# A change to a kernel

A Trainium2 kernel in raw Bass. Each change is traced through the code before it is run; then its result is given, and at the end why.

## The inputs

From the reference program:

~~~python
kernel_name = 'mk_gnn_preln_d1_gnn_r8_7dddfc'
_drawn_inputs = setup_inputs
def setup_inputs(seed: int=0):
    np.random.seed(seed)
    _w = jnp.asarray
    def _rec_inputs():
        import jax
        import jax.numpy as jnp
        _gk = jax.random.key(seed)
        x = -0.0003713 + 1 * jax.random.normal(jax.random.fold_in(_gk, 1), (6250, 256), jnp.float32)
        _s = jax.random.randint(jax.random.fold_in(_gk, 2), (50000,), 0, 6250, jnp.int32)
        _d = jax.random.randint(jax.random.fold_in(_gk, 3), (50000,), 0, 6250, jnp.int32)
        _loop = jnp.arange(6250, dtype=jnp.int32)
        src = jnp.concatenate([_s, _d, _loop])
        dst = jnp.concatenate([_d, _s, _loop])
        _o = jnp.argsort(dst, stable=True)
        src = src[_o]
        dst = dst[_o]
        return (x, src, dst)
    x, src, dst = _rec_inputs()
    def _L0_gnn_setup():
        import jax, jax.numpy as jnp
        import numpy as np
        N, E, D, K, L = (6250, 200000, 256, 4, 2)
        TAU = 1.0
        def _scatter_mean(src, row, num_segments):
            sums = jax.ops.segment_sum(src, row, num_segments=num_segments)
            cnt = jax.ops.segment_sum(jnp.ones((src.shape[0],), dtype=src.dtype), row, num_segments=num_segments)
            return sums / jnp.maximum(cnt, 1.0)[:, None]
        key = jax.random.key(seed)
        k1, k2, k3, k4, k5 = jax.random.split(key, 5)
        x = jax.random.normal(k1, (N, D), dtype=jnp.float32)
        edge_index = jax.random.randint(k2, (2, E), 0, N, dtype=jnp.int64)
        lim_w = float(np.sqrt(6.0 / (2 * D + D)))
        W = jax.random.uniform(k3, (L, K, 2 * D, D), minval=-lim_w, maxval=lim_w, dtype=jnp.float32)
        lim_e = float(np.sqrt(1.0 / D))
        envW = jax.random.uniform(k4, (L, D, K), minval=-lim_e, maxval=lim_e, dtype=jnp.float32)
        envb = jax.random.uniform(k5, (L, K), minval=-lim_e, maxval=lim_e, dtype=jnp.float32)
        return {'x': x, 'edge_index': edge_index, 'W': W, 'envW': envW, 'envb': envb}
    _L0_gnn_all = _L0_gnn_setup()
    _L0_gnn_in = {k: v for k, v in _L0_gnn_all.items() if k in ('W', 'envW', 'envb')}
    del _L0_gnn_all
    return {'x': x, 'src': src, 'dst': dst, 'L0_gnn_W': _L0_gnn_in['W'], 'L0_gnn_envW': _L0_gnn_in['envW'], 'L0_gnn_envb': _L0_gnn_in['envb']}
def setup_inputs(seed=0):
    import zlib
    import numpy as np
    out = dict(_drawn_inputs(seed))
    spreads = {}
    factors = {'L0_gnn_envb': 4.672}
    for name, (base, spread) in spreads.items():
        noise = np.random.default_rng([zlib.crc32(name.encode()), seed]).standard_normal(out[name].shape)
        drawn = base * np.exp(spread * noise) if base else spread * noise
        out[name] = jnp.asarray(drawn.astype(out[name].dtype))
    for name, factor in factors.items():
        out[name] = (out[name] * factor).astype(out[name].dtype)
    return out
~~~

## The kernel

This version passes the check below. Parts that the changes do not touch are left out, as marked.

~~~python
from contextlib import ExitStack
import concourse.bass as bass
from concourse import mybir
P = 128
ALU = mybir.AluOpType
ACT = mybir.ActivationFunctionType
AX = mybir.AxisListType
F32 = mybir.dt.float32
BF16 = mybir.dt.bfloat16
F16 = mybir.dt.float16
F32R = mybir.dt.float32r
I32 = mybir.dt.int32
# ... lines 13 to 17 left out
UT = 2
RU = 12
LOAD = 7
PER_ROUND = 2
WIN = 5
PAIRS_IN = (7, 6)
# ... lines 24 to 26 left out
LO_BITS = 15
HIGH_BITS = -(1 << 12)
STAGE = 4
def gnn_kernel(nc, x, src, dst, W, envW, envb, out):
    N, D = x.shape
    E = src.shape[0]
# ... lines 33 to 35 left out
    NB = -(-N // P)
    TAIL = N - (NB - 1) * P
    R = (NB - 1) // (PER_ROUND + 1)
    SPARSE = R * PER_ROUND + 1
    DENSE = R
    R_ALL = (NB - 1) // PER_ROUND
    assert SPARSE + DENSE == NB and L == 2 and TAIL < P
    assert R_ALL * PER_ROUND + 1 == NB
    U = -(-E // (P * UT * RU)) * RU
    TURNS_ALL = U // RU
    TILES = U * UT
    PAIRS = TILES // 2
    STREAM = (NB - 1) * (U - 1) + U
# ... lines 49 to 51 left out
    XG = -(-NB // LOAD)
    HALF = K * D // 2
    assert PAIRS <= HALF
    WPB = -(-P // WIN)
    WPAIRS = WPB // 2
    WINS = DENSE * WPB
    WC = next(c for c in range(1, 99) if DENSE % c == 0 and WINS // c <= P)
    WP = WINS // WC
    KEYS = NB * WIN
    assert WPB % 2 == 0 and sum(PAIRS_IN) == WPAIRS and len(PAIRS_IN) == PER_ROUND and 2 * KEYS <= 512
    assert WINS <= HALF and E >= P
    DIV = 1024 // WIN + 1
    assert all((b * DIV) >> 10 == b // WIN for b in range(P))
    ROW = 2 * D + 2
# ... lines 66 to 71 left out
    BP = 0
    DM = NB + 1
    RR = DM + R_ALL + 2
    TT = RR + 1
    PN = TT + 1
# ... lines 77 to 81 left out
    def sem(name):
        return ctx.enter_context(nc.semaphore(name))
    def take(eng, s, n=1):
        eng.wait_ge(s, n)
        eng.sem_inc(s, -n)
    with ctx:
        zp_dram = [nc.dram_tensor(f"zp{l}_dram", (NB * P, 2 * D), F32).ap() for l in range(L)]
        a_dram = nc.dram_tensor("a_dram", (DENSE, P, NB * P), U8).ap()
        src_dram = nc.dram_tensor("src_dram", (P, TILES), I32).ap()
        zp = sb("zp", [P, NB, ROW], F32R)
# ... lines 92 to 98 left out
        key_w = sb("key_w", [P, WINS], F16)
        lo_w = sb("lo_w", [P, WINS], F16)
# ... lines 101 to 103 left out
        plan = sb("plan", [1, PN], I32)
# ... lines 105 to 116 left out
        mix = sb("mix", [P, D])
        z_out = sb("z_out", [P, D])
        parts = sb("parts", [P, 2 * D])
        x_in = parts[:, 0:D]
        nodes = sb("nodes", [P, P])
        flag = sb("flag", [1, 4])
        turns_f = sb("turns_f", [1, 4])
        round_no = sb("round_no", [1, R_ALL + 2])
        agg_ps = psum("agg_ps", [P, 2, 512])
        turn_ps = psum("turn_ps", [P, 2, DC, P])
        lg_ps = psum("lg_ps", [P, 512])
        mix_ps = [psum(f"mix{i}_ps", [P, HALF]) for i in range(2)]
        win_ps = [psum(f"win{i}_ps", [P, 512]) for i in range(2)]
# ... lines 130 to 133 left out
        s_w = [sem(f"weights{l}_loaded") for l in range(L)]
        s_x = [sem(f"x{g}_loaded") for g in range(XG)]
        s_pad = sem("pads_written")
# ... lines 137 to 142 stand in the diff
        s_moved = sem("turned_edges_moved")
        s_srcst = sem("turned_src_stored")
        s_cmp = sem("firsts_compared")
# ... lines 146 to 152 left out
        s_wturn = sem("window_edges_turned")
# ... lines 154 to 156 left out
        s_aggr = sem("x_mean_var_ready")
        s_std = sem("x_std_ready")
        s_norm = sem("norm_terms_ready")
# ... lines 160 to 165 stand in the diff
        s_gath = [[sem(f"unit{k}_gathered{l}") for k in range(RU)] for l in range(L)]
        s_idx = [[sem(f"idx_staged{l}_{h}") for h in range(2)] for l in range(L)]
        s_landed = [sem(f"units_landed{l}") for l in range(L)]
        s_free = [sem(f"units_free{l}") for l in range(L)]
        s_ones = sem("ring_ones_written")
# ... lines 171 to 175 left out
        s_win = [sem(f"window_pair{p}_summed") for p in range(2)]
        s_wfree = [sem(f"window_pair{p}_free") for p in range(2)]
# ... lines 178 to 204 left out
        s_zload = [sem(f"z1_parts{g}_loaded") for g in range(XG)]
# ... lines 206 to 214 left out
        with edge_ctx:
# ... lines 216 to 229 left out
            XB = 4
            xs = ed("xs", [P, XB, LOAD, D])
            src_t = ed("src_t", [P, TILES], I32)
            block_end = ed("block_end", [P, NB])
            win_edge = ed("win_edge", [P, DENSE, WPB])
            win_base = parts[:, 0:WINS]
# ... lines 236 to 244 left out
            cf = mean[0:1, 0:NB + 2]
            turn_row = turn_ps[0:1, :, :, :].rearrange("o a c n -> o (a c n)")[:, 0:WINS]
            all_lo = z_out[0:1, P:P + NB]
            lohi = turned_m[0:1, :, 0:NB]
            lohi2 = mix[0:1, 0:2 * NB].rearrange("o (h n) -> o h n", h=2)
            ints = turned_z[0:1, :, 0:NB].bitcast(I32)
# ... lines 251 to 255 left out
            high = [spare[:, i * LOAD * D:(i + 1) * LOAD * D].rearrange("p (t d) -> p t d", d=D) for i in range(2)]
# ... lines 257 to 286 left out
            def xrange(g):
                return g * LOAD, min((g + 1) * LOAD, NB)
            def value(t):
                return rows_of(t // LOAD)[:, t % LOAD, :]
            with nc.Block() as block:
                @block.sync
                def _(sp):
                    def load_x(g):
                        a, b = xrange(g)
                        full = b - 1 if b == NB else b
                        if b == NB:
                            sp.dma_start(rows_of(g)[0:TAIL, b - 1 - a, :], x[(NB - 1) * P:N, :]).then_inc(s_x[g], 16)
                        if full > a:
                            sp.dma_start(rows_of(g)[:, 0:full - a, :], x[a * P:full * P, :].rearrange(
                                "(t p) d -> p t d", p=P)).then_inc(s_x[g], 16)
                    sp.wait_ge(s_pad, 1)
                    load_edges(sp, src_i, src, 0, s_src)
                    for g in range(3):
                        load_x(g)
                    sp.wait_ge(s_pad, 2)
                    load_edges(sp, dst_i, dst, 0, s_dst)
                    sp.wait_ge(s_pad, 3)
                    load_edges(sp, nxt_i, dst, 1, s_nxt)
                    sp.dma_start(envb_sb[0:1, :, :], envb.rearrange("(o l) k -> o l k", o=1)).then_inc(s_env, 16)
                    for l in range(L):
                        with nc.allow_non_contiguous_dma(reason="16-byte rows, once"):
                            sp.dma_start(envw_sb[:, l, :, :], envW[l].rearrange(
                                "(c p) k -> p c k", p=P)).then_inc(s_env, 16)
                    load_x(XB - 1)
                    for g in range(XG):
                        a, b = xrange(g)
# ... lines 318 to 328 stand in the diff
                    nc.gpsimd.memset(src_i[:, last, :], 0).then_inc(s_pad, 1)
                    nc.gpsimd.memset(dst_i[:, last, :], NO_NODE).then_inc(s_pad, 1)
                    nc.gpsimd.memset(ident[:], 0.0).then_inc(s_pool0, 1)
# ... lines 332 to 343 left out
                    nc.gpsimd.iota(win_edge[:], pattern=[[P, DENSE], [WIN, WPB]], base=SPARSE * P, channel_multiplier=0,
                                   allow_small_or_imprecise_dtypes=True).then_inc(s_const, 1)
                    count_up(win_base, KEYS, WINS, SPARSE * WPB * KEYS).then_inc(s_const, 1)
                    count_up(all_lo, U - 1, NB, 0).then_inc(s_const, 1)
                    count_up(round_no[:], 1, R_ALL + 2, 0).then_inc(s_const, 1)
                    nc.gpsimd.memset(zp[:, :, 2 * D:].bitcast(F32), 1.0).then_inc(s_const, 1)
                    count_up(key16[:], 1, KEYS, 0).then_inc(s_const, 1)
# ... lines 351 to 361 left out
                def _(dve):
                    def settle(ins):
                        ins.then_inc(s_vec, 1)
                        take(dve, s_vec)
                    def row_stats(g):
                        a, b = xrange(g)
# ... lines 368 to 373 left out
                    def row_norms(g):
                        a, b = xrange(g)
# ... lines 376 to 378 left out
                        nc.vector.scalar_tensor_tensor(out=nbias[:, a:b], in0=mv[:, a:b, 0], scalar=-1.0,
                                                       in1=rstd[:, a:b], op0=ALU.mult,
                                                       op1=ALU.mult).then_inc(s_norm, 1)
                    def take_high(g):
                        a, b = xrange(g)
                        what = rows_of(g)[:, 0:b - a, :]
                        if g >= 2:
                            dve.wait_ge(s_highst, g - 1)
                            dve.wait_ge(s_low, g - 1)
# ... lines 388 to 393 stand in the diff
                        nc.vector.tensor_tensor(zp[:, a:b, D:2 * D], rows_of(g)[:, 0:b - a, :], high[g % 2][:, 0:b - a, :],
                                                ALU.subtract).then_inc(s_low, 1)
                    def compare_firsts():
# ... lines 397 to 400 left out
                        for c in range(CH):
                            for h in range(2):
                                nc.vector.tensor_scalar(compared[:, c, h, :].rearrange("p (a b) -> p a b", b=WPB),
                                                        win_edge[0:PR, :, :],
                                                        dst_f[:, c, h * P:h * P + 1], None,
                                                        ALU.is_gt).then_inc(s_cmp, 1)
                    def window_starts():
                        dve.wait_ge(s_thr, 1)
                        settle(nc.vector.tensor_scalar(start_f[:], win_ps[0][0:WP, 0:WC], -1.0, 0.0, ALU.add, ALU.max))
                        settle(nc.vector.tensor_scalar(start_f[:], start_f[:], float(P), float(E - P), ALU.mult,
                                                       ALU.min))
                        nc.vector.tensor_copy(thr[:], win_ps[1][0:WP, 0:WC])
# ... lines 413 to 422 left out
                    def window_edges():
                        dve.wait_ge(s_winld, 2 * 16 * WC)
                        nc.vector.tensor_copy(win_f[0][:], win_src[:]).then_inc(s_winf, 1)
                        nc.vector.tensor_copy(win_f[1][:], win_dst[:]).then_inc(s_winf, 1)
                    def compare_blocks():
                        for c in range(CH):
                            nc.vector.tensor_scalar(dst_f[:, c, 0:NB], block_end[0:PR, :], dst_f[:, c, 0:1], None,
                                                    ALU.is_gt).then_inc(s_cmp2, 1)
                    def move_turned(i):
                        table, h = (src_t, dst_t)[i // 2], i % 2
                        dve.wait_ge(s_turned, i + 1)
                        to = table[:, 0:TILES].rearrange("p (v h) -> p v h", h=2)[:, :, h]
                        if i < 2:
                            nc.vector.tensor_copy(to, mix_ps[h][:, 0:PAIRS]).then_inc(s_moved, 1)
                        else:
                            nc.vector.tensor_scalar(to, mix_ps[h][:, 0:PAIRS], float(FAR), None,
                                                    ALU.min).then_inc(s_moved, 1)
                    def sum_falls():
                        dve.wait_ge(s_nxt, edge_dmas(1))
                        dve.wait_ge(s_turned, 2)
                        settle(nc.vector.tensor_tensor(fall, dst_i, nxt_i, ALU.is_gt))
                        settle(nc.vector.reduce_sum(falls[:, 0:1], fall, AX.XY))
# ... lines 445 to 475 stand in the diff
                    move_turned(1)
                    dve.wait_ge(s_moved, 2)
                    nc.vector.tensor_copy(gather_idx[:], src_t[:, 0:SLOTS])
                    for g in range(XG):
# ... lines 480 to 485 left out
                        if g == ROWS_AT - 1:
                            compare_firsts()
                        if g == ROWS_AT:
# ... lines 489 to 504 stand in the diff
                    def roots(g):
                        a, b = xrange(g)
                        act.wait_ge(s_aggr, b)
                        nc.scalar.activation(std[:, a:b], mv[:, a:b, 1], ACT.Sqrt, bias=eps[:, 0:1]).then_inc(s_std, 1)
                    def place_high(g):
                        a, b = xrange(g)
                        act.wait_ge(s_high, g + 1)
                        nc.scalar.activation(zp[:, a:b, 0:D], high[g % 2][:, 0:b - a, :], ACT.Copy).then_inc(s_highst, 1)
                    nc.scalar.activation(warm[:], eps[0:1, :], ACT.Sqrt)
                    roots(0)
                    for g in range(XG):
                        a, b = xrange(g)
                        act.wait_ge(s_norm, 2 * g + 2)
# ... lines 518 to 524 stand in the diff
                    place_high(XG - 1)
                @block.tensor
                def _(pe):
                    pe.wait_ge(s_const, CONSTS)
                    def turn_edges(i):
                        edges, h = (src_f, dst_f)[i // 2], i % 2
                        pe.wait_ge((s_srcf, s_dstf)[i // 2], 1)
                        if i >= 2:
                            pe.wait_ge(s_moved, i - 1)
# ... lines 534 to 542 left out
                    for c in range(WC):
                        for i in range(CH):
                            for h in range(2):
                                pe.matmul(win_ps[0][0:WP, c:c + 1], compared[:, i, h, of_block(c)],
# ... lines 547 to 557 left out
                    for i in range(2):
                        pe.wait_ge(s_winf, i + 1)
                        for c in range(WC):
                            mm = pe.transpose(win_ps[i][:, of_block(c)], win_f[i][:, c, :], ident[0:WP, 0:WP])
                    mm.then_inc(s_wturn, 1)
                    counts = lg_ps[0:1, 0:NB + 2]
# ... lines 564 to 569 left out
                    pe.wait_ge(s_moved, 4)
# ... lines 571 to 574 left out
        def mb(name, shape, dt=F32):
            return main_ctx.enter_context(nc.sbuf_tensor(name, shape, dt))
        STRAIGHT, PLACES = 9, 10
        EARLY = 8
        with main_ctx:
            ring = mb("ring", [P, RU, UT, ROW], F32R)
# ... lines 581 to 587 stand in the diff
            def turns_of(eng):
                units = eng.value_load(plan[0:1, TT:TT + 1], min_val=2 * RU, max_val=STREAM + RU - 1)
                return nc.s_assert_within(eng.snap(units // RU), 2, -(-STREAM // RU),
                                          skip_runtime_bounds_check_because="units + RU - 1 over RU")
            def sparse_block(eng, r, i):
                return nc.s_assert_within(eng.snap(r * PER_ROUND + i), 0, NB - 1,
                                          skip_runtime_bounds_check_because="rounds * blocks_per_round < NB")
            def dense_block(eng, dn):
                return eng.snap(dn + SPARSE)
            def table_no(value):
                return nc.s_assert_within(value, 0, DENSE - 1, skip_runtime_bounds_check_because="loaded so")
            def dense_no(eng, r):
                return eng.value_load(plan[0:1, bass.ds(r + DM, 1)], min_val=0, max_val=DENSE - 1)
            def units_of(eng, blk):
                packed = eng.value_load(plan[0:1, bass.ds(blk + BP, 1)], min_val=1 << LO_BITS,
                                        max_val=(STREAM << LO_BITS) + STREAM)
                lo = nc.s_assert_within(eng.snap(packed % (1 << LO_BITS)), 0, STREAM - 1,
                                        skip_runtime_bounds_check_because="packed so")
                hi = nc.s_assert_within(eng.snap(packed >> LO_BITS), 1, STREAM,
                                        skip_runtime_bounds_check_because="packed so")
                return lo, hi
            def unit_no(u):
                return nc.s_assert_within(u, 0, STREAM - 1,
                                          skip_runtime_bounds_check_because="lo <= unit < hi <= stream")
            SPARSE_BANK, DENSE_BANK = 0, 1
            PAIR_FROM = [sum(PAIRS_IN[:g]) for g in range(PER_ROUND + 1)]
            def reload_rows(eng, g):
                a, b = xrange(g)
                eng.dma_start(zp[:, a:b, 0:2 * D].bitcast(F32), zp_dram[1][a * P:b * P, :].rearrange(
                    "(t p) d -> p t d", p=P)).then_inc(s_zload[g], 16)
            with nc.Block() as block:
# ... lines 619 to 625 stand in the diff
                                take(pool, s_idx[l][k // (RU // 2)], 16)
                            take(pool, s_free[l])
                            for t in range(UT):
                                s = k * UT + t
                                pool.indirect_dma_start(
                                    out=ring[:, k, t, 0:2 * D].bitcast(F32), out_offset=None, in_=zp_dram[l],
# ... lines 632 to 643 left out
                def _(sp):
                    for h in range(2):
                        sp.sem_inc(s_idx[0][h], 16)
                    sp.wait_ge(s_srcst, 16)
                    half = SLOTS // 2
                    def load_list(l, h, after):
                        sp.dma_start(gather_idx[:, h * half:(h + 1) * half],
                                     src_dram[:, bass.ds(after * SLOTS + h * half, half)]).then_inc(s_idx[l][h], 16)
                    for k in range(RU):
                        sp.wait_ge(s_gath[0][k], 16 * UT)
                        sp.sem_inc(s_landed[0], 1)
                        if k % (RU // 2) == RU // 2 - 1:
                            load_list(0, k // (RU // 2), 1)
                    sp.wait_ge(s_plan, 1)
                    turns = turns_of(sp)
                    for l in range(L):
                        if l:
                            for h in range(2):
                                take(sp, s_idx[0][h], 16)
                                sp.dma_start(gather_idx[:, h * half:(h + 1) * half],
                                             src_dram[:, h * half:(h + 1) * half]).then_inc(s_idx[l][h], 16)
                            sp.wait_ge(s_zkept, 1)
                            for g in LATER_GROUPS:
                                reload_rows(sp, g)
                            sp.wait_ge(s_z1[1], 1)
                            for g in LAST_GROUPS:
                                reload_rows(sp, g)
                        with sp.Fori(0 if l else 1, turns) as turn:
                            after = sp.snap((turn + 1) % TURNS_ALL)
                            for k in range(RU):
                                sp.wait_ge(s_gath[l][k], turn * (16 * UT) + 16 * UT)
                                sp.sem_inc(s_landed[l], 1)
                                if k % (RU // 2) == RU // 2 - 1:
                                    load_list(l, k // (RU // 2), after)
                    for h in range(2):
                        sp.wait_ge(s_idx[L - 1][h], 16)
                @block.vector
                def _(dve):
# ... lines 682 to 734 stand in the diff
                    for i in range(2):
                        dve.sem_inc(s_keyfree[i], 1)
                    others_from = dve.alloc_register("others_from")
# ... lines 738 to 741 left out
                    def compare(u, place, units=1):
                        first = dve.snap((u % U) * UT)
                        n = units * UT
                        return nc.vector.tensor_tensor(
                            onehot[:, place:place + units, :, :].rearrange("p u t n -> p (u t) n"),
                            nodes[:].unsqueeze(1).to_broadcast([P, n, P]),
                            dst_t[:, bass.ds(first, n)].unsqueeze(2).to_broadcast([P, n, P]),
# ... lines 749 to 761 left out
                    def look_ahead(blk):
                        lo, hi = units_of(dve, blk)
# ... lines 764 to 800 left out
                    def keep_z(blk):
                        whole = zp[:, bass.ds(blk, 1), :]
                        nc.vector.tensor_tensor(z_in[:], whole[:, :, 0:D].bitcast(F32),
                                                whole[:, :, D:2 * D].bitcast(F32), ALU.add).then_inc(s_zin, 1)
                    def take_mean(l, blk, bank):
# ... lines 806 to 809 left out
                        nc.vector.tensor_scalar(mean[:], agg_ps[:, bank, 0:D], rcnt[:, bass.ds(blk, 1)], None,
                                                ALU.mult).then_inc(s_mean, 1)
                    def take_logits(l):
# ... lines 813 to 815 left out
                        nc.vector.tensor_reduce(negmax[:], logits[:], AX.X, ALU.max, negate=True).then_inc(s_nmax, 1)
                    def take_weights():
                        take(dve, s_ex)
                        settle(nc.vector.reciprocal(rsum[:], ex[:, K:K + 1]))
                        nc.vector.tensor_scalar(wts[:], ex[:], rsum[:, 0:1], None, ALU.mult).then_inc(s_wts, 1)
                    def combine_half(i):
                        take(dve, s_half[i])
                        for k in range(K // 2):
                            ins = nc.vector.scalar_tensor_tensor(
# ... lines 825 to 827 left out
                            if i and k == K // 2 - 1:
                                ins.then_inc(s_over, 1)
# ... lines 830 to 833 left out
                    def result():
# ... lines 835 to 838 left out
                        nc.vector.scalar_tensor_tensor(out=z_out[:], in0=mix[:], scalar=0.0, in1=x_in,
                                                       op0=ALU.max, op1=ALU.add).then_inc(s_res, 1)
                    def split():
# ... lines 842 to 844 left out
                        nc.vector.tensor_tensor(parts[:, D:2 * D], z_out[:], parts[:, 0:D],
                                                ALU.subtract).then_inc(s_lo, 1)
                    def dense_slot(l, r, dn, split_last):
                        following = sparse_block(dve, r, 1)
                        take_logits(l)
                        lo, hi = units_of(dve, following)
# ... lines 851 to 906 left out
                    for l in range(L):
                        first = l == 0
                        zero = dve.snap(rounds * 0)
                        lo, hi = units_of(dve, sparse_block(dve, zero, 0))
# ... lines 911 to 950 left out
                def _(act):
# ... lines 952 to 966 left out
                    def move_pair(g, j):
# ... lines 968 to 975 left out
                        if at + 2 * WIN <= P:
                            nc.scalar.activation(counts_sb[:, :, at:at + 2 * WIN].rearrange(
                                "p c (v n) -> p c v n", n=WIN), two, ACT.Copy).then_inc(s_evac, 1)
# ... lines 979 to 986 left out
                    def store_counts(dn):
                        act.dma_start(a_dram[bass.ds(dn, 1), :, :].rearrange("o p e -> p (o e)"),
                                      counts_sb[:].rearrange("p c n -> p (c n)")).then_inc(s_ast, 16)
# ... lines 990 to 998 left out
                    def fetch_x(blk):
# ... lines 1000 to 1003 left out
                        with act.Else():
                            act.dma_start(parts[0:TAIL, 0:D], x[(NB - 1) * P:N, :]).then_inc(s_xin, 16)
# ... lines 1006 to 1136 left out
                    for l in range(L):
                        first = l == 0
# ... lines 1139 to 1187 left out
                def _(pe):
# ... lines 1189 to 1201 left out
                    def header(blk):
                        lo, hi = units_of(pe, blk)
# ... lines 1204 to 1206 left out
                    def add(l, head, bank, place, at=None, frees="last"):
# ... lines 1208 to 1254 left out
                    def window_pair(j):
                        p = j % 2
                        take(pe, s_wfree[p])
                        if j == 0 or j == 2:
                            take(pe, s_key[j // 2])
                        for v in range(2):
                            mm = pe.matmul(win_ps[p][:, v * KEYS:(v + 1) * KEYS], win_lo[:, 2 * j + v, :],
                                           win_key[:, 2 * j + v, :], start=True, stop=True, skip_group_check=True)
                        mm.then_inc(s_win[p], 1)
# ... lines 1264 to 1408 left out
                    pe.wait_ge(s_ones, 1)
                    for l in range(L):
                        first = l == 0
                        if not first:
# ... lines 1413 to 1415 left out
                        head = header(sparse_block(pe, zero, 0))
                        places(head)
                        logits_of(l)
# ... lines 1419 to 1427 stand in the diff
                                unit(l, head, SPARSE_BANK, i)
# ... lines 1429 to 1439 stand in the diff
                        dense_slot(l, zero, True)
                        with pe.Fori(0, pe.snap(rounds - 1)) as r:
                            next_head = rest_slot(l, r, first)
                            first_slot(l, next_head, first)
# ... lines 1444 to 1470 left out
~~~

## The check

Each version is built for the chip and then run in the instruction-level simulator with its race detector on. The run must end, and the outputs must be finite and agree with the reference within bounds. A version can fail by a data race, a semaphore race, a deadlock, NaN or inf, wrong values, a read of memory that it has not written, or a refusal by the build. The simulator fills memory that was never written with NaN and refuses most reads of bytes that still belong to an earlier tile.

## Change 1, to the kernel above

~~~diff
--- before.py
+++ after.py
@@ -137,6 +137,7 @@
         s_const = sem("constants_ready")
         s_pool0 = sem("gpsimd_prep_step")
         s_vec = sem("vector_step")
+        s_kvec = sem("vector_key_step")
         s_dstf = sem("dst_as_float")
         s_srcf = sem("src_as_float")
         s_turned = sem("edges_turned")
@@ -160,6 +161,7 @@
         s_h = sem("h_ready")
         s_high = sem("h_high_bits_ready")
         s_highst = sem("h_high_part_placed")
+        s_highdve = sem("h_high_part_placed_by_vector")
         s_low = sem("h_low_part_ready")
         s_bias = sem("biases_spread")
         s_hst = [sem(f"h{g}_stored") for g in range(XG)]
@@ -318,11 +320,14 @@
                         sp.wait_ge(s_low, g + 1)
                         if g + XB < XG:
                             load_x(g + XB)
-                        sp.wait_ge(s_highst, g + 1)
+                        if g == XG - 2:
+                            sp.wait_ge(s_moved, 2)
+                            sp.dma_start(src_dram, src_t[:]).then_inc(s_srcst, 16)
+                            sp.wait_ge(s_highdve, 1)
+                        else:
+                            sp.wait_ge(s_highst, g + 1 if g < XG - 2 else g)
                         sp.dma_start(zp_dram[0][a * P:b * P, :].rearrange("(t p) d -> p t d", p=P),
                                      zp[:, a:b, 0:2 * D].bitcast(F32)).then_inc(s_hst[g], 16)
-                    sp.wait_ge(s_moved, 2)
-                    sp.dma_start(src_dram, src_t[:]).then_inc(s_srcst, 16)
                 @block.gpsimd
                 def _(pool):
                     last = CH - 1
@@ -388,6 +393,9 @@
                         dve.wait_ge(s_h, b)
                         nc.vector.tensor_scalar(high[g % 2][:, 0:b - a, :].bitcast(I32), what.bitcast(I32), HIGH_BITS, None,
                                                 ALU.bitwise_and).then_inc(s_high, 1)
+                    def place_high_here(g):
+                        a, b = xrange(g)
+                        nc.vector.tensor_copy(zp[:, a:b, 0:D], high[g % 2][:, 0:b - a, :]).then_inc(s_highdve, 1)
                     def low_part(g):
                         a, b = xrange(g)
                         dve.wait_ge(s_high, g + 1)
@@ -445,31 +453,6 @@
                         settle(nc.vector.tensor_tensor(fall[:, :, 0:2], dst_i[:, :, 0:2 * P:P],
                                                        nxt_i[:, :, P - 1:2 * P:P], ALU.is_equal))
                         nc.vector.reduce_sum(falls[:, 1:2], fall[:, :, 0:2], AX.XY).then_inc(s_cmp2, 1)
-                    def make_keys():
-                        room = [xs[:, i, :, :].rearrange("p t d -> p (t d)") for i in range(2)]
-                        t_n, t_a, t_b = [room[0][:, i * WINS:(i + 1) * WINS].bitcast(I32) for i in range(3)]
-                        t_c, key = room[1][:, 0:WINS].bitcast(I32), room[1][:, WINS:2 * WINS]
-                        assert 3 * WINS <= LOAD * D
-                        dve.wait_ge(s_low, XG)
-                        dve.wait_ge(s_wturn, 1)
-                        settle(nc.vector.tensor_copy(t_n, win_ps[1][:, 0:WINS]))
-                        nc.vector.tensor_scalar(t_b, t_n, P - 1, None, ALU.bitwise_and)
-                        settle(nc.vector.tensor_scalar(t_a, t_n, 7, None, ALU.logical_shift_right))
-                        settle(nc.vector.tensor_scalar(t_c, t_b, float(DIV), None, ALU.mult))
-                        settle(nc.vector.tensor_scalar(t_c, t_c, 10, None, ALU.logical_shift_right))
-                        settle(nc.vector.scalar_tensor_tensor(out=key, in0=t_c, scalar=float(KEYS - WIN), in1=t_b,
-                                                              op0=ALU.mult, op1=ALU.add))
-                        settle(nc.vector.scalar_tensor_tensor(out=key, in0=t_a, scalar=float(WPB * KEYS), in1=key,
-                                                              op0=ALU.mult, op1=ALU.add))
-                        settle(nc.vector.tensor_copy(t_b, win_ps[0][:, 0:WINS]))
-                        nc.vector.tensor_scalar(t_a, t_b, P - 1, None, ALU.bitwise_and)
-                        settle(nc.vector.tensor_scalar(t_n, t_b, 7, None, ALU.logical_shift_right))
-                        nc.vector.tensor_copy(lo_w[:], t_a)
-                        settle(nc.vector.scalar_tensor_tensor(out=key, in0=t_n, scalar=float(WIN), in1=key,
-                                                              op0=ALU.mult, op1=ALU.add))
-                        settle(nc.vector.tensor_tensor(key, key, win_base, ALU.subtract))
-                        settle(nc.vector.tensor_scalar(key, key, -1.0, float(KEYS), ALU.max, ALU.min))
-                        settle(nc.vector.tensor_copy(key_w[:], key))
                     dve.wait_ge(s_src, edge_dmas(0))
                     nc.vector.tensor_copy(src_f, src_i).then_inc(s_srcf, 1)
                     move_turned(0)
@@ -489,16 +472,16 @@
                             window_starts()
                         if g == EDGES_AT:
                             window_firsts()
+                    place_high_here(XG - 2)
                     take_high(XG - 1)
                     low_part(XG - 1)
-                    window_edges()
                     move_turned(2)
                     move_turned(3)
                     compare_blocks()
                     dve.wait_ge(s_moved, 4)
                     nc.vector.tensor_copy(dst_t[:, TILES:], dst_t[:, 0:UT])
                     sum_falls()
-                    make_keys()
+                    window_edges()
                 @block.scalar
                 def _(act):
                     act.wait_ge(s_const, CONSTS)
@@ -518,7 +501,7 @@
                         for t in range(a, b):
                             nc.scalar.activation(value(t), value(t), ACT.Relu,
                                                  bias=nbias[:, t:t + 1], scale=rstd[:, t:t + 1]).then_inc(s_h, 1)
-                        if g:
+                        if g and g < XG - 1:
                             place_high(g - 1)
                         if g + 1 < XG:
                             roots(g + 1)
@@ -581,7 +564,8 @@
             onehot = mb("onehot", [P, PLACES, UT, P], F32R)
             counts_sb = mb("counts_sb", [P, NB, P], U8)
             win_lo = mb("win_lo", [P, 2 * max(PAIRS_IN), P], BF16)
-            win_key = mb("win_key", [P, 2 * max(PAIRS_IN), KEYS], BF16)
+            win_key_row = mb("win_key", [P, 2 * max(PAIRS_IN) * KEYS], BF16)
+            win_key = win_key_row[:].rearrange("p (v n) -> p v n", n=KEYS)
             stage = mb("stage", [P, 2, STAGE, P], F32R)
             def rounds_of(eng):
                 return eng.value_load(plan[0:1, RR:RR + 1], min_val=R, max_val=R_ALL)
@@ -619,7 +603,6 @@
                 @block.gpsimd
                 def _(pool):
                     pool.wait_ge(s_srcst, 16)
-                    nc.gpsimd.memset(ring[:, :, :, 2 * D:].bitcast(F32), 1.0).then_inc(s_ones, 1)
                     def gather_turn(l):
                         for k in range(RU):
                             if k % (RU // 2) == 0:
@@ -682,53 +665,106 @@
                     def settle(ins):
                         ins.then_inc(s_vec, 1)
                         take(dve, s_vec)
-                    def make_plan():
+                    def settle_key(ins):
+                        ins.then_inc(s_kvec, 1)
+                        take(dve, s_kvec)
+                    def make_plan_and_keys():
                         win_n = win_lo[0:1].rearrange("o v n -> o (v n)")[:, 0:2 * (WINS + 1)].bitcast(F32)
+                        room = win_key_row[:].bitcast(I32)
+                        t_n, t_a, t_b, t_c = [room[:, i * WINS:(i + 1) * WINS] for i in range(4)]
+                        key = counts_sb[:].rearrange("p c n -> p (c n)")[:, 0:4 * WINS].bitcast(F32)
+                        assert 8 * WINS <= 2 * max(PAIRS_IN) * KEYS
                         dve.wait_ge(s_count, 1)
                         nc.vector.memset(win_n[:, WINS:], float(E))
                         nc.vector.tensor_copy(win_n[:, 0:WINS], turn_row)
-                        settle(nc.vector.tensor_copy(cf, lg_ps[0:1, 0:NB + 2]))
+                        nc.vector.tensor_copy(cf, lg_ps[0:1, 0:NB + 2]).then_inc(s_vec, 1)
+                        dve.wait_ge(s_wturn, 1)
+                        nc.vector.tensor_copy(t_n, win_ps[1][:, 0:WINS])
+                        nc.vector.tensor_copy(t_a, win_ps[0][:, 0:WINS]).then_inc(s_kvec, 1)
                         hi = cf[:, 0:NB]
-                        settle(nc.vector.tensor_tensor(win_n[:, 0:WINS], win_n[:, 1:WINS + 1], win_n[:, 0:WINS],
-                                                       ALU.subtract))
-                        settle(nc.vector.tensor_reduce(flag[:, 2:3], win_n[:, 0:WINS], AX.X, ALU.max))
-                        settle(nc.vector.tensor_scalar(flag[:, 2:3], flag[:, 2:3], float(P), None, ALU.is_gt))
-                        settle(nc.vector.tensor_tensor(flag[:, 0:1], cf[:, NB:NB + 1], cf[:, NB + 1:NB + 2], ALU.add))
-                        settle(nc.vector.tensor_tensor(flag[:, 0:1], flag[:, 0:1], flag[:, 2:3], ALU.add))
-                        settle(nc.vector.tensor_scalar(flag[:, 0:1], flag[:, 0:1], 1.0, None, ALU.max))
-                        settle(nc.vector.tensor_scalar(flag[:, 1:2], flag[:, 0:1], -1.0, 1.0, ALU.mult, ALU.add))
+                        take(dve, s_vec)
+                        nc.vector.tensor_tensor(win_n[:, 0:WINS], win_n[:, 1:WINS + 1], win_n[:, 0:WINS],
+                                                ALU.subtract).then_inc(s_vec, 1)
+                        take(dve, s_kvec)
+                        nc.vector.tensor_scalar(t_b, t_n, P - 1, None, ALU.bitwise_and)
+                        nc.vector.tensor_scalar(t_c, t_a, P - 1, None, ALU.bitwise_and)
+                        nc.vector.tensor_scalar(t_n, t_n, 7, None, ALU.logical_shift_right)
+                        nc.vector.tensor_scalar(t_a, t_a, 7, None, ALU.logical_shift_right).then_inc(s_kvec, 1)
+                        take(dve, s_vec)
+                        nc.vector.tensor_reduce(flag[:, 2:3], win_n[:, 0:WINS], AX.X, ALU.max).then_inc(s_vec, 1)
+                        take(dve, s_kvec)
+                        nc.vector.tensor_copy(lo_w[:], t_c).then_inc(s_kvec, 1)
+                        take(dve, s_vec)
+                        nc.vector.tensor_scalar(flag[:, 2:3], flag[:, 2:3], float(P), None, ALU.is_gt).then_inc(s_vec, 1)
+                        take(dve, s_kvec)
+                        nc.vector.tensor_scalar(t_c, t_b, float(DIV), None, ALU.mult).then_inc(s_kvec, 1)
+                        take(dve, s_vec)
+                        nc.vector.tensor_tensor(flag[:, 0:1], cf[:, NB:NB + 1], cf[:, NB + 1:NB + 2],
+                                                ALU.add).then_inc(s_vec, 1)
+                        take(dve, s_kvec)
+                        nc.vector.tensor_scalar(t_c, t_c, 10, None, ALU.logical_shift_right).then_inc(s_kvec, 1)
+                        take(dve, s_vec)
+                        nc.vector.tensor_tensor(flag[:, 0:1], flag[:, 0:1], flag[:, 2:3], ALU.add).then_inc(s_vec, 1)
+                        take(dve, s_kvec)
+                        nc.vector.scalar_tensor_tensor(out=key, in0=t_c, scalar=float(KEYS - WIN), in1=t_b,
+                                                       op0=ALU.mult, op1=ALU.add).then_inc(s_kvec, 1)
+                        take(dve, s_vec)
+                        nc.vector.tensor_scalar(flag[:, 0:1], flag[:, 0:1], 1.0, None, ALU.min).then_inc(s_vec, 1)
+                        take(dve, s_kvec)
+                        nc.vector.scalar_tensor_tensor(out=key, in0=t_n, scalar=float(WPB * KEYS), in1=key,
+                                                       op0=ALU.mult, op1=ALU.add).then_inc(s_kvec, 1)
+                        take(dve, s_vec)
+                        nc.vector.tensor_scalar(flag[:, 1:2], flag[:, 0:1], -1.0, 1.0, ALU.mult,
+                                                ALU.add).then_inc(s_vec, 1)
                         every, some = flag[:, 0:1], flag[:, 1:2]
-                        settle(nc.vector.memset(lohi, 0.0))
-                        settle(nc.vector.tensor_scalar(lohi[:, 1, :], hi, 1.0, None, ALU.max))
-                        settle(nc.vector.tensor_scalar(lohi[:, 0, 1:NB], lohi[:, 1, 0:NB - 1], -1.0, None, ALU.add))
+                        take(dve, s_kvec)
+                        nc.vector.scalar_tensor_tensor(out=key, in0=t_a, scalar=float(WIN), in1=key,
+                                                       op0=ALU.mult, op1=ALU.add).then_inc(s_kvec, 1)
+                        take(dve, s_vec)
+                        nc.vector.memset(lohi, 0.0).then_inc(s_vec, 1)
                         nc.vector.tensor_scalar(lohi2[:, 0, :], all_lo, every, None, ALU.mult)
-                        settle(nc.vector.tensor_scalar(lohi2[:, 1, :], all_lo, float(U), every, ALU.add, ALU.mult))
-                        settle(nc.vector.scalar_tensor_tensor(out=lohi, in0=lohi, scalar=some, in1=lohi2,
-                                                              op0=ALU.mult, op1=ALU.add))
-                        settle(nc.vector.tensor_copy(ints[:, :, 0:NB], lohi))
-                        settle(nc.vector.tensor_scalar(ints[:, 1, 0:NB], ints[:, 1, 0:NB], LO_BITS, None,
-                                                       ALU.logical_shift_left))
-                        settle(nc.vector.tensor_tensor(plan[:, BP:BP + NB], ints[:, 0, 0:NB], ints[:, 1, 0:NB],
-                                                       ALU.bitwise_or))
-                        settle(nc.vector.tensor_scalar(plan[:, DM:DM + R_ALL + 2], round_no[:], float(DENSE - 1), None,
-                                                       ALU.min))
-                        settle(nc.vector.tensor_scalar(turns_f[:, 0:1], every, float(R_ALL - R), float(R), ALU.mult,
-                                                       ALU.add))
-                        settle(nc.vector.tensor_copy(plan[:, RR:RR + 1], turns_f[:, 0:1]))
-                        settle(nc.vector.tensor_scalar(turns_f[:, 1:2], lohi[:, 1, SPARSE - 1:SPARSE], some, None,
-                                                       ALU.mult))
+                        nc.vector.tensor_scalar(lohi2[:, 1, :], all_lo, float(U), every, ALU.add, ALU.mult)
+                        take(dve, s_vec)
+                        nc.vector.tensor_scalar(lohi[:, 1, :], hi, 1.0, None, ALU.max).then_inc(s_vec, 1)
+                        take(dve, s_kvec)
+                        nc.vector.tensor_tensor(key, key, win_base, ALU.subtract).then_inc(s_kvec, 1)
+                        take(dve, s_vec)
+                        nc.vector.tensor_scalar(lohi[:, 0, 1:NB], lohi[:, 1, 0:NB - 1], -1.0, None,
+                                                ALU.add).then_inc(s_vec, 1)
+                        take(dve, s_kvec)
+                        nc.vector.tensor_scalar(key, key, -1.0, float(KEYS), ALU.max, ALU.min).then_inc(s_kvec, 1)
+                        take(dve, s_vec)
+                        nc.vector.scalar_tensor_tensor(out=lohi, in0=lohi, scalar=some, in1=lohi2,
+                                                       op0=ALU.mult, op1=ALU.add).then_inc(s_vec, 1)
+                        take(dve, s_kvec)
+                        nc.vector.tensor_copy(key_w[:], key).then_inc(s_kvec, 1)
+                        nc.vector.tensor_scalar(turns_f[:, 0:1], every, float(R_ALL - R), float(R), ALU.mult, ALU.add)
+                        take(dve, s_vec)
+                        nc.vector.tensor_copy(ints[:, :, 0:NB], lohi).then_inc(s_vec, 1)
+                        nc.vector.tensor_scalar(turns_f[:, 1:2], lohi[:, 1, SPARSE - 1:SPARSE], some, None, ALU.mult)
+                        nc.vector.tensor_scalar(plan[:, DM:DM + R_ALL + 2], round_no[:], float(DENSE - 1), None, ALU.min)
+                        take(dve, s_vec)
+                        nc.vector.tensor_scalar(ints[:, 1, 0:NB], ints[:, 1, 0:NB], LO_BITS, None,
+                                                ALU.logical_shift_left).then_inc(s_vec, 1)
+                        nc.vector.tensor_copy(plan[:, RR:RR + 1], turns_f[:, 0:1])
+                        take(dve, s_vec)
+                        nc.vector.tensor_tensor(plan[:, BP:BP + NB], ints[:, 0, 0:NB], ints[:, 1, 0:NB],
+                                                ALU.bitwise_or).then_inc(s_vec, 1)
+                        take(dve, s_vec)
                         settle(nc.vector.scalar_tensor_tensor(out=turns_f[:, 2:3], in0=lohi[:, 1, NB - 1:NB],
                                                               scalar=every, in1=turns_f[:, 1:2], op0=ALU.mult,
                                                               op1=ALU.add))
                         settle(nc.vector.tensor_scalar(turns_f[:, 3:4], turns_f[:, 2:3], float(RU - 1),
                                                        float(2 * RU), ALU.add, ALU.max))
                         nc.vector.tensor_copy(plan[:, TT:TT + 1], turns_f[:, 3:4]).then_inc(s_plan, 1)
-                    make_plan()
+                        take(dve, s_kvec)
+                    dve.wait_ge(s_srcst, 16)
+                    nc.vector.memset(ring[:, :, :, 2 * D:].bitcast(F32), 1.0).then_inc(s_ones, 1)
+                    make_plan_and_keys()
                     dve.wait_ge(s_plan, 1)
                     rounds = rounds_of(dve)
                     dve.wait_ge(s_bias, 1)
                     settle(nc.vector.tensor_copy(bias[:], mix_ps[0][:, 0:L * K]))
-                    dve.wait_ge(s_srcst, 16)
                     dve.sem_inc(s_mixfree[0], 1)
                     dve.sem_inc(s_mixfree[1], 1)
                     dve.sem_inc(s_lgfree, 1)
@@ -1419,9 +1455,6 @@
                         pe.wait_ge(s_w[l], 16 * CC)
                         product(0)
                         product(1)
-                        if first:
-                            for j in range(PAIRS_IN[0]):
-                                window_pair(j)
                         take(pe, s_landed[l])
                         with pe.If(head["n"] >= STRAIGHT):
                             for i in range(STRAIGHT):
@@ -1429,11 +1462,12 @@
                         with pe.Else():
                             few_units(l, head, SPARSE_BANK)
                         more_units(l, head, SPARSE_BANK)
-                        if first:
-                            for j in range(PAIRS_IN[1]):
-                                window_pair(j)
                         pe.matmul(agg_ps[:, SPARSE_BANK, 2 * P + P:], ident[:], ident[:], start=False, stop=True,
                                   skip_group_check=True).then_inc(s_agg, 1)
+                        if first:
+                            for g in range(PER_ROUND):
+                                for j in range(PAIRS_IN[g]):
+                                    window_pair(j)
                         if not first:
                             for g in range(XG):
                                 pe.wait_ge(s_zload[g], 16)
~~~

### Trace

1. The diff, in order.
- New semaphores `s_kvec` and `s_highdve`.
- Sync: the `src_dram` store moves to g = XG-2, and the waits before the `zp_dram[0]` stores change.
- Vector: `place_high_here` is added, `make_keys` is removed from the edge block, and `window_edges` moves to the end.
- Scalar: `place_high` is skipped for group XG-2.
- `win_key` becomes a view of flat `win_key_row`.
- The ring's ones are written by Vector instead of GpSimd.
- Plan and keys are interleaved on `s_vec` and `s_kvec`, with scratch in `win_lo`, `win_key_row` and `counts_sb`. `ALU.max` becomes `ALU.min` on the flag.
- PE: both window groups move behind `s_agg` in the first slot.

2. Constants: NB = 49, R = 16, SPARSE = 33, DENSE = 16, R_ALL = 24, XG = 7. WPB = 26, WINS = 416, KEYS = 245. U = ceil(106250/3072)*12 = 420.

3. `s_highst` counts. Scalar's loop now places g-1 for g = 1..5, so groups 0..4, then `place_high(XG - 1)` places group 6: six increments. `take_high(6)` asks for `s_highst` >= 5, which groups 0..4 meet, and that frees high[0] from group 4. Sync asks for g+1 for g = 0..4, then `s_highdve` >= 1 at g = 5, then 6 at g = 6. The sixth increment is group 6's own placement. The counts close.

4. Does `place_high_here(5)` read high[1] before it is complete? `low_part(g)` waits `s_high >= g + 1`; its calls for earlier groups are in left-out lines. The printed tail has take_high and low_part only for group 6, so group 5 must be done in the loop, and low_part(5) waits for 6, the completion of take_high(5). `take_high(6)` writes high[0], so high[1] stays intact. The copy goes SBUF fp32 to the F32R tile, legal on Vector, and sync waits for its semaphore before the store.

5. Early `src_dram` store: `s_moved` >= 2 covers both writes of src_t, and Vector increments it before the group loop. Sync has also waited `s_low` >= 6 by then, so the `gather_idx` copy is behind it too. The store used to imply that Scalar's last placement was over; now it does not. Reuse of edge memory by main tiles then rests on the end of `nc.Block()`. The `dst_t[:, TILES:]` copy already crossed with no semaphore of its own. No printed line shows a new unordered pair.

6. `window_edges` moved behind `move_turned(2)` and `(3)`. Could PE need `s_winf` before it turns edges 2 and 3? The transposes wait `s_winf`; where `turn_edges(2)` is called is left out (534 to 542 or 547 to 557, or 564 to 569). After the transposes come the counts and then `pe.wait_ge(s_moved, 4)`, which places the turns somewhere before that wait. The call order cannot be decided from the printed lines. Whether `fall` shares bytes with `win_src` is also left out.

7. Scratch sizes. win_n takes 834 bf16 of 14*128 = 1792. The four t arrays take 4*416 = 1664 int32 words of 1715, and the assert holds with 3328 <= 3430. key takes 1664 bytes of the 6272 in counts_sb. Later users come after: `win_lo` and `win_key` are filled behind this code, and counts_sb is filled by `move_pair` after window products. The last `take(dve, s_kvec)` closes key_w.

8. Key arithmetic. t_n holds dst from win_ps[1], t_a holds src from win_ps[0]. Then t_b = dst & 127, t_c = src & 127, t_n = dst >> 7, t_a = src >> 7. lo_w takes t_c, and its step is taken before t_c becomes t_b*DIV >> 10. key = t_c*240 + t_b, plus t_n*26*245, plus t_a*5, minus win_base: the same sum as the removed code. Writing t_n and t_a in place after the masks read them is a same-queue write after read, with no wait between.

9. Semaphore counts. `s_vec` goes 1 at cf, then each take precedes the next increment; `s_kvec` goes 1 at the t_a copy and alternates likewise. The last takes leave both at 0. Each read after write was followed: flag[2:3] through reduce, is_gt, add; lohi[1] before lohi[0]; turns_f[0:1] precedes the ints copy whose increment is taken before plan[RR]; turns_f[1:2] precedes the shift that is taken. The warning that DRAIN does not order a read after a write is met by these waits.

10. The moved read of `win_base = parts[:, 0:WINS]` now sits in the main block. `fetch_x` writes parts[:, 0:D] by DMA. Sparse block numbers derive from `rounds`, loaded from plan, which needs `s_plan`; the subtract is completed by a take before `s_plan` is incremented. Scalar's exact waits are left out. By that chain the read precedes the overwrite.

11. `s_wturn` and PSUM: the wait stands before both win_ps reads, and its increment is on the last transpose. PE rewrites win_ps only behind `s_key`. That closes it.

12. Ring ones: Vector waits `s_srcst`, writes columns 2D onward, PE waits `s_ones`; the gathers write 0:2D. Disjoint bytes.

13. The flag. With max the flag was at least 1, so every block took all units and `some` was 0 or below. With min, sorted dst gives falls of 0, windows average 85 edges with a spread near 9, under 128, so every = 0 and some = 1. Rounds become 16, inside min_val R. lohi is taken as counted; TT uses lohi[1, 32]. The intended path becomes live: about 9 or 10 units a block, which matches STRAIGHT = 9 and PLACES = 10.

14. PE window order. Before: seven pairs, units, six pairs, `s_agg`. Now: units, `s_agg`, then 7 and 6. Vector's keys for group 1 need the buffer that group 0 frees. A hang arises only if Vector makes group 1's keys before one-hots that the units still need. Lines 911 to 950 are left out; nothing printed shows that order. take_mean gets its increment earlier, which harms nothing. Pair parity, j = 6 then j = 0, both on p = 0, is covered by `s_wfree`.

15. Weighing: counts, scratch, key sums and handshakes all close. The riskiest new access is the main-block read of `win_base`, closed by `take(dve, s_kvec)` ahead of the `s_plan` increment. The remaining risks are a hang from the moved windows or moved `window_edges`, and wrong values from the newly live dense path; none follows from a printed line. A pass is forecast.

Verdict before the run: it passes the check (chance of passing: 69 in 100).

### Result

The version passed the check. It also gave the right result on a Trainium2 chip.

## Why change 1 passed

A near version failed with a data race:

~~~text
RaceCondition: Single-core race (core 0)
WRITE(ring) without proper synchronization with prior op READ(src_t) that updates turned_src_stored to 16, but this WRITE only waited on turned_src_stored >= 0. The prior op is SDMA packets on HWDGE queue of SP (qSPDynamicHW) engines 0,1,2,3,4,5,6,7,8,9,10,11,12,13,14,15 (#27 on engine 0).
Prior Instruction I-97 :  SP DMACopy wait:S[turned_edges_moved]>=2 out=[dt.int32@src_dram_set:[[840, 128], [1, 840]]] in=[dt.int32@src_t_set:[[840, 128], [1, 840]]] queue=qSPDynamicHW mode=Copy oob_is_err=True cce_op=AluOpType.bypass single_packet=False ant_dge_precooked=True  update:S[turned_src_stored]+=16
[cut]
~~~

From that version to this one:

~~~diff
--- before.py
+++ after.py
@@ -322,4 +322,6 @@
                             load_x(g + XB)
                         if g == XG - 2:
+                            sp.wait_ge(s_moved, 2)
+                            sp.dma_start(src_dram, src_t[:]).then_inc(s_srcst, 16)
                             sp.wait_ge(s_highdve, 1)
                         else:
@@ -327,6 +329,4 @@
                         sp.dma_start(zp_dram[0][a * P:b * P, :].rearrange("(t p) d -> p t d", p=P),
                                      zp[:, a:b, 0:2 * D].bitcast(F32)).then_inc(s_hst[g], 16)
-                    sp.wait_ge(s_moved, 2)
-                    sp.dma_start(src_dram, src_t[:]).then_inc(s_srcst, 16)
                 @block.gpsimd
                 def _(pool):
@@ -759,4 +759,5 @@
                         nc.vector.tensor_copy(plan[:, TT:TT + 1], turns_f[:, 3:4]).then_inc(s_plan, 1)
                         take(dve, s_kvec)
+                    dve.wait_ge(s_srcst, 16)
                     nc.vector.memset(ring[:, :, :, 2 * D:].bitcast(F32), 1.0).then_inc(s_ones, 1)
                     make_plan_and_keys()
@@ -765,5 +766,4 @@
                     dve.wait_ge(s_bias, 1)
                     settle(nc.vector.tensor_copy(bias[:], mix_ps[0][:, 0:L * K]))
-                    dve.wait_ge(s_srcst, 16)
                     dve.sem_inc(s_mixfree[0], 1)
                     dve.sem_inc(s_mixfree[1], 1)
~~~

The place most easily broken is the ring's ones. `src_t` lives in the edge context and `ring` in the main context, so the two may share bytes; the message confirms it by setting WRITE(ring) against READ(src_t). That read is the SP DMA `sp.dma_start(src_dram, src_t[:])`. Its issue ends Sync's program step, but its data may still be moving when the next block starts. The rule, from the DMA skill page, is that only the full completion count shows that a DMA is done.

In the kernel before the change GpSimd wrote the ones behind `pool.wait_ge(s_srcst, 16)`. The change gives that write to Vector, which does not inherit GpSimd's wait. In the near version the memset came first and Vector's `dve.wait_ge(s_srcst, 16)` only after the bias copy, hence "only waited on turned_src_stored >= 0". This version puts the wait directly before the memset, so every later Vector write of main tiles is behind it too.

Issuing the store at `g == XG - 2` makes it start sooner. `s_moved` >= 2 still covers both writes of `src_t` before the store reads them. That the wait alone would suffice with the store at its old place is not run.

The trace in hindsight. The forecast was right. Step 12 quoted the wait before the memset, but used it only for ring columns against gathers and never for `src_t`. Step 5 says: "Reuse of edge memory by main tiles then rests on the end of `nc.Block()`". In this version `dve.wait_ge(s_srcst, 16)` puts the memset behind the store as well; the near version had the same block end, but issued the store after the last `zp_dram[0]` store, and raced. The recounted numbers hold: U = 420, WINS = 416, KEYS = 245, six `s_highst` increments, 3328 against 3430. Steps 6 and 14 left doubts on lines not printed, and steps 4 and 10 leaned partly on such lines; the pass settles the feared hang from the moved window work and wrong values from the dense path for this input.

To carry over. When a first write into reused SBUF moves to another engine, check that the new engine is behind the completion of any DMA still reading the old tile: for instance by its own wait on the completion semaphore, or by a later signal from an engine that has waited. The end of a block did not order such a DMA in the near version.
